# A change to a kernel

A Trainium2 kernel in raw Bass. Each change is traced through the code before it is run; then its result is given, and at the end why.

## The inputs

From the reference program:

~~~python
kernel_name = 'mk_decoder_preln_d1_seqx_r4_b41b0b'
~~~

The reference program's inputs, by name, type and shape:

~~~text
x: float32 [2, 512, 512]
ctx_2048: float32 [2, 1024, 512]
L0_attn_Wq: float32 [512, 512]
L0_attn_Wk: float32 [512, 512]
L0_attn_Wv: float32 [512, 512]
L0_attn_Wo: float32 [512, 512]
L0_attn_gamma: float32 [32]
L0_attn_beta: float32 [32]
L0_xattn_Wq: float32 [512, 512]
L0_xattn_bq: float32 [512]
L0_xattn_Wkv: float32 [512, 1024]
L0_xattn_bkv: float32 [1024]
L0_xattn_Wp: float32 [512, 512]
L0_xattn_bp: float32 [512]
L0_ffn_gate_w: float32 [8, 512]
L0_ffn_w1: float32 [8, 352, 512]
L0_ffn_w2: float32 [8, 352, 512]
L0_ffn_w3: float32 [8, 512, 352]
L0_ffn_sw1: float32 [704, 512]
L0_ffn_sw2: float32 [704, 512]
L0_ffn_sw3: float32 [512, 704]
~~~

## The kernel

This version passes the check below. Parts that the changes do not touch are left out, as marked.

~~~python
from contextlib import ExitStack
from math import log
import concourse.bass as bass
from concourse import mybir
F32 = mybir.dt.float32
# ... lines 6 to 12 stand in the diff
ACT = mybir.ActivationFunctionType
AX_X = mybir.AxisListType.X
ABSMAX = bass.bass_isa.ReduceOp.absmax
P = 128
B, S, C = 2, 512, 512
TOKENS = B * S
TT = TOKENS // P
H, D = 16, 32
CK = C // P
HG = C // P
GH = P // D
BT = S // P
KEYS = 2 * 1024
KT = KEYS // P
LN_EPS = 1e-05
ATT_EPS = 1e-05
MAGIC = 12582912.0
# ... lines 30 to 36 stand in the diff
def constants(nc, ctx):
    def sb(name, shape, dt):
        return ctx.enter_context(nc.sbuf_tensor(name, shape, dt))
    x_res = sb("x_res", [P, TT, C], F32)
    ident = sb("ident", [P, P], F32)
    ident_bf = sb("ident_bf", [P, P], BF16)
    ident16 = sb("ident16", [P, P], F16)
    mask = sb("mask", [P, P], F32)
    minus_half = sb("minus_half", [P, 2 * H], F32)
    minus_one = sb("minus_one", [P, H], F32)
    made = ctx.enter_context(nc.semaphore("const_made"))
    with nc.Block(no_gpsimd_drain=True) as block:
        @block.gpsimd
        def _(pool):
            nc.gpsimd.memset(minus_half[:, :], -0.5)
            nc.gpsimd.memset(minus_one[:, :], -1.0)
            nc.gpsimd.memset(ident[:, :], 0.0).then_inc(made, 1)
            nc.gpsimd.memset(mask[:, :], 1.0).then_inc(made, 1)
            pool.wait_ge(made, 2)
            nc.gpsimd.affine_select(out=ident[:, :], in_=ident[:, :], compare_op=ALU.not_equal, fill=1.0, base=0,
                                    pattern=[[-1, P]], channel_multiplier=1).then_inc(made, 1)
            nc.gpsimd.affine_select(out=mask[:, :], in_=mask[:, :], compare_op=ALU.is_ge, fill=0.0, base=0,
                                    pattern=[[1, P]], channel_multiplier=-1).then_inc(made, 1)
            pool.wait_ge(made, 4)
            nc.gpsimd.tensor_copy(ident_bf[:, :], ident[:, :]).then_inc(made, 1)
            nc.gpsimd.tensor_copy(ident16[:, :], ident[:, :]).then_inc(made, 1)
            pool.wait_ge(made, 6)
    return x_res, (ident, mask, minus_half, minus_one, ident16, ident_bf)
# ... lines 65 to 71 left out
def self_attention(nc, x_dram, w_dram, gamma_dram, beta_dram, ctxT_dram, raw0, raw0_in, wkv_dram, wkv_in, stage, x_res,
                   ident, mask, minus_half, slots_dram, mv_out):
    with ExitStack() as ctx:
        def sb(name, shape, dt):
            return ctx.enter_context(nc.sbuf_tensor(name, shape, dt))
        def psum(name, shape, dt):
            return ctx.enter_context(nc.psum_tensor(name, shape, dt))
        made = []
        def sem(name):
            made.append(ctx.enter_context(nc.semaphore("sa_" + name)))
            return made[-1]
        w_hi = sb("sa_w_hi", [P, 4, CK, C], F32R)
        w_lo = sb("sa_w_lo", [P, 4, CK, C], F32R)
        att = stage[:, :, :].rearrange("p (k h) n -> p k h n", k=BT)
        w_raw = att[:, :, :, :]
# ... lines 87 to 95 left out
        y = sb("sa_y", [P, 2, 2 * H, D], F32)
        sq = sb("sa_sq", [P, 2, 2 * H, D], F32)
# ... lines 98 to 104 left out
        ones = sb("sa_ones", [P, D], F32)
# ... lines 106 to 112 left out
        tb = [psum(f"sa_tb{i}", [P, 512], F32) for i in range(2)]
        pj = [psum(f"sa_pj{i}", [P, 512], F32) for i in range(2)]
        sc = [psum(f"sa_sc{i}", [P, 512], F32) for i in range(GH)]
# ... lines 116 to 119 left out
        w_in = [sem(f"w_in{i}") for i in range(5)]
# ... lines 121 to 146 left out
        av_ok = sem("av_ok")
# ... lines 148 to 152 left out
        out_read = sem("out_read")
# ... lines 154 to 162 left out
        ROUNDS = [slice(0, 1), slice(1, 2), slice(2, 4), slice(4, 6), slice(6, TT)]
# ... lines 164 to 197 left out
        def _(pool):
# ... lines 199 to 202 left out
            def power(r):
                pool.wait_ge(ve_ok, r + 1)
                tiles = ROUNDS[r]
# ... lines 206 to 233 left out
        def _(act):
# ... lines 235 to 260 left out
            def roots(n):
                act.wait_ge(vs_ok, n + 1)
                nc.scalar.activation(root[:, n % 2, 0:H], vsum[:, n % 2, 0:H], ACT.Sqrt, bias=eps[:, 0:1])
                nc.scalar.activation(root[:, n % 2, H:2 * H], vsum[:, n % 2, H:2 * H], ACT.Sqrt, bias=eps[:, 1:2],
                                     scale=1.0 / D).then_inc(root_ok, 1)
# ... lines 266 to 321 left out
        def _(v_):
# ... lines 323 to 327 left out
            def statistics(r):
                tiles = ROUNDS[r]
# ... lines 330 to 466 left out
        def _(pe):
# ... lines 468 to 511 left out
            def scores(step):
                n, part = step // PARTS, step % PARTS
                hg = n % HG
                if step * GH + GH > RING:
                    pe.wait_ge(att_ok, step * GH + GH - RING)
                for kt in ((0,), (1,), (2, 3))[part]:
                    for j in range(GH):
                        rows = slice(D * j, D * (j + 1))
                        ins = nc.tensor.matmul(ring[(step * GH + j) % RING][:, cols_of(kt)],
                                               kT[rows, hg, kt * P:(kt + 1) * P], qT[rows, hg, kt * P:S],
                                               start=True, stop=True, tile_position=(D * j, 0))
                        if kt != 2:
                            ins.then_inc(s_ok, 1)
            def values(step):
                n, part = step // PARTS, step % PARTS
                b, hg = n // HG, n % HG
                if part == 0 and hg:
                    pe.wait_ge(nd_read, 2 * n)
                for kt in ((0,), (1,), (2, 3))[part]:
                    pe.wait_ge(masked, n * BT + kt + 1)
                    for j in range(GH):
                        rows = slice(D * j, D * (j + 1))
                        nc.tensor.matmul(num[rows, kt * P:S], v[:, b * BT + kt, (hg * GH + j) * D:(hg * GH + j + 1) * D],
                                         spread(kt, j), start=(kt == 0), stop=(kt == BT - 1))
                    for j in range(GH):
                        rows = slice(D * j, D * (j + 1))
                        ins = nc.tensor.matmul(den[rows, kt * P:S], ones[:, :], spread(kt, j),
                                               start=(kt == 0), stop=(kt == BT - 1))
                    ins.then_inc(av_ok, 1)
# ... lines 541 to 605 left out
def at_least(n, first):
    return not isinstance(n, int) or n >= first
# ... lines 608 to 610 left out
def keys_values_queries(nc, ctxT_dram, raw0, raw0_in, wkv_in, wq_dram, wq_in, wq_views, bkv_dram, bq_dram, w_hi, w_lo, k_parts,
                        v_raw, v_step, v_rstep, x_res, mv, rstd, q_int, q_step, q_nstep, minus_half, ident, ident_bf):
    scale = float(D) ** -0.5
    wq_raw, wq_hi, wq_lo = wq_views
    with ExitStack() as ctx:
        def sb(name, shape, dt):
            return ctx.enter_context(nc.sbuf_tensor(name, shape, dt))
        def psum(name, shape, dt):
            return ctx.enter_context(nc.psum_tensor(name, shape, dt))
        def sem(name):
            return ctx.enter_context(nc.semaphore("ck_" + name))
# ... lines 622 to 625 left out
        bias = sb("ck_bias", [P, 2 * C], F32)
# ... lines 627 to 645 left out
        tr = [psum(f"ck_tr{i}", [3 * D, H, P], BF16) for i in range(2)]
# ... lines 647 to 649 left out
        whi_ok = sem("whi_ok")
        wlo_ok = sem("wlo_ok")
# ... lines 652 to 667 left out
        tr_read = sem("tr_read")
# ... lines 669 to 686 left out
        def tiles(engine, step_of):
# ... lines 688 to 696 left out
        def per_head(x):
            return x.unsqueeze(2).broadcast_to([P, H, D])
        def heads(x):
            return x.rearrange("p (h d) -> p h d", h=H)
        @block.sync
        def _(sp):
            def load(g, slot):
                sp.dma_start(raw[slot][:, :, :], ctxT[:, :, bass.ds(g * BLOCK_TILES * P, BLOCK_TILES * P)])\
                  .then_inc(raw_in[slot], 16)
            load(1, 1)
            sp.dma_start(bias[:, :], bkv_dram.partition_broadcast(P)).then_inc(b_in, 16)
# ... lines 708 to 715 left out
        def _(pool):
            def low_context(t, n):
                pool.wait_ge(chi_ok, n + 1)
                nc.gpsimd.tensor_tensor(c_lo[:, t % 2, :, :], raw_tile(t), c_hi[:, t % 2, :, :].bitcast(F32),
                                        ALU.subtract).then_inc(clo_ok, 1)
            def key_rests(u, n):
                pool.wait_ge(kint_ok, n + 1)
                if at_least(n, 1):
                    pool.wait_ge(rest_ok, n)
                nc.gpsimd.tensor_tensor(kq[:, :, :], kint[:, u, :, :], per_head(step[:, u, :]), ALU.mult).then_inc(kq_ok, 1)
                pool.wait_ge(hi_ok, n + 1)
                if at_least(n, 2):
                    pool.wait_ge(lo_ok, n - 1)
                nc.gpsimd.tensor_tensor(rest[:, u, :, :], kq[:, :, :], parts[:, u, :, 0, :], ALU.subtract).then_inc(rest_ok, 1)
            def norm(c):
                if c >= 2:
                    pool.wait_ge(zT_ok, c - 1)
                nc.gpsimd.tensor_scalar(z[:, c % 2, :], x_res[:, c, :], rstd[:, c:c + 1], shift[:, c:c + 1],
                                        ALU.mult, ALU.add).then_inc(z_ok, 1)
# ... lines 735 to 738 left out
            tiles(pool, step_of)
            pool.wait_ge(ve_ok, 2)
            nc.gpsimd.tensor_tensor(rstd[:, :], ve[:, :], minus_half[:, 0:TT], ALU.pow).then_inc(rstd_ok, 1)
            pool.wait_ge(rstd_ok, 1)
            nc.gpsimd.tensor_tensor(shift[:, :], nmean[:, :], rstd[:, :], ALU.mult).then_inc(rstd_ok, 1)
            pool.wait_ge(rstd_ok, 2)
            norm(0)
            key_rests(0, KT - 2)
            norm(1)
            key_rests(1, KT - 1)
            for c in range(2, TT):
                norm(c)
            pool.wait_ge(top_ok, TURNS)
            nc.gpsimd.partition_all_reduce(v_step[:, :], own_top[:, :], P, ABSMAX).then_inc(all_top, 1)
        @block.scalar
        def _(act):
            def high_context(t, n, turn):
                if t % BLOCK_TILES == 0:
                    act.wait_ge(raw_in[t // BLOCK_TILES], 16 * turn + 16)
                if at_least(n, 2):
                    act.wait_ge(v_ok, n - 1)
                nc.scalar.copy(c_hi[:, t % 2, :, :], raw_tile(t)).then_inc(chi_ok, 1)
            def high_weights(m, ks):
                act.wait_ge(wkv_in[m], 16)
# ... lines 763 to 769 stand in the diff
            def middle_keys(u, n):
                act.wait_ge(rest_ok, n + 1)
                nc.scalar.copy(parts[:, u, :, 1, :], rest[:, u, :, :]).then_inc(mid_ok, 1)
            def high_z(c):
                act.wait_ge(zT_ok, c + 1)
                if c < 2:
                    act.wait_ge(v_ok, KT - 1 + c)
                else:
                    act.wait_ge(pq_ok, c - 1)
                nc.scalar.copy(c_hi[:, c % 2, :, :], row_halves(vb[c % 2][:, :], CK)).then_inc(zhi_ok, 1)
            def triple(c):
                act.wait_ge(q1_ok, c + 1)
                act.wait_ge(tr_ok, KT + c - 1)
                nc.scalar.copy(parts[:, c % 2, :, :, :], q1[:, c % 2, :, :].unsqueeze(2).broadcast_to([P, H, 3, D]))\
                    .then_inc(q3_ok, 1)
            def keep_queries(c):
                act.wait_ge(tr_ok, KT + c + 1)
                nc.scalar.copy(q_int[0:3 * D, c, :, :], tr[c % 2][:, :, :]).then_inc(tr_read, 1)
            def step_of(t, n, turn):
                u = t % 2
                if not (isinstance(n, int) and n < 2):
# ... lines 791 to 796 left out
                if isinstance(n, int) and n == LOOP_TILES - 1:
                    act.wait_ge(wq_in, 16)
                    nc.scalar.copy(wq_hi[:, :, :], wq_raw[:, :, :]).then_inc(wq_hi_ok, 1)
            high_context(0, 0, 0)
            high_weights(0, slice(0, 2))
            high_weights(0, slice(2, 4))
            high_weights(1, slice(0, 4))
            high_context(1, 1, 0)
            tiles(act, step_of)
# ... lines 806 to 827 left out
        def _(v_):
            LINKS = 4
            def low_weights(m, ks, done):
                v_.wait_ge(whi_ok, done)
                nc.vector.tensor_tensor(w_lo[:, ks, m * C:(m + 1) * C], wkv_part(v_raw, m)[:, ks, :],
                                        w_hi[:, ks, m * C:(m + 1) * C].bitcast(F32), ALU.subtract).then_inc(wlo_ok, 1)
            def quantise_keys(u, n):
# ... lines 835 to 839 left out
                if at_least(n, 1):
                    v_.wait_ge(kint_ok, n)
                v_.wait_ge(k_ok, n + 1)
                nc.vector.tensor_tensor(kf[:, :, :], heads(kb[u][:, :]), heads(bias[:, 0:C]), ALU.add).then_inc(kf_ok, 1)
                v_.wait_ge(kf_ok, n + 1)
                link(nc.vector.tensor_reduce(rstep[:, :], kf[:, :, :], AX_X, ALU.max, apply_absolute_value=True))
                if at_least(n, 2):
                    v_.wait_ge(kq_ok, n - 1)
                link(nc.vector.tensor_scalar(step[:, u, :], rstep[:, :], 1.0 / QMAX, Q_FLOOR, ALU.mult, ALU.max))
                link(nc.vector.reciprocal(rstep[:, :], step[:, u, :]))
                link(nc.vector.tensor_tensor(kf[:, :, :], kf[:, :, :], per_head(rstep[:, :]), ALU.mult))
                nc.vector.tensor_scalar(kint[:, u, :, :], kf[:, :, :], MAGIC, MAGIC, ALU.add, ALU.subtract).then_inc(kint_ok, 1)
                assert links[0] == LINKS
            def values(u, n):
                v_.wait_ge(v_ok, n + 1)
                nc.vector.tensor_tensor(v_raw[:, bass.ds(n, 1), :].rearrange("p a c -> p (a c)"), vb[u][:, :],
                                        bias[:, C:2 * C], ALU.add).then_inc(vf_ok, 1)
            def low_keys(u, n):
                v_.wait_ge(mid_ok, n + 1)
                nc.vector.tensor_tensor(parts[:, u, :, 2, :], rest[:, u, :, :], parts[:, u, :, 1, :],
                                        ALU.subtract).then_inc(lo_ok, 1)
            def largest_of_turn(into, n, cols, made):
                nc.vector.tensor_reduce(into[:, cols], v_raw[:, bass.ds(n, LOOP_TILES), cols].rearrange("p t c -> p c t"),
                                        AX_X, ALU.max, apply_absolute_value=True).then_inc(made, 1)
            def keep_largest(turns, made):
                v_.wait_ge(turn_ok, made)
                v_.wait_ge(top_ok, turns)
                nc.vector.tensor_tensor(own_top[:, :], own_top[:, :], turn_top[:, :], ALU.max).then_inc(top_ok, 1)
            def statistics(n, done):
                nc.vector.bn_stats(stats[:, :], x_res[:, n, :]).then_inc(chain, 1)
                v_.wait_ge(chain, done + 1)
                nc.vector.bn_aggr(mv[:, n, :], stats[:, :]).then_inc(chain, 1)
                v_.wait_ge(chain, done + 2)
            def step_of(t, n, turn):
                u = t % 2
                quantise_keys(u, n)
                values(u, n)
                turn_done = t == LOOP_TILES - 1 and not (isinstance(n, int) and n == KT - 1)
                if turn_done:
                    v_.wait_ge(vf_ok, n + 1)
                    if not isinstance(n, int):
# ... lines 881 to 883 left out
                if turn_done:
                    if isinstance(n, int):
# ... lines 886 to 891 left out
                elif isinstance(n, int) and n == LAST:
                    nc.vector.tensor_scalar(ve[:, :], mv[:, :, 1], LN_EPS, None, ALU.add).then_inc(ve_ok, 1)
                    nc.vector.tensor_scalar(nmean[:, :], mv[:, :, 0], -1.0, None, ALU.mult).then_inc(ve_ok, 1)
                if isinstance(n, int) and LAST <= n < LAST + 2:
                    ks = slice(2 * (n - LAST), 2 * (n - LAST) + 2)
                    v_.wait_ge(wq_hi_ok, 1)
                    nc.vector.tensor_tensor(wq_lo[:, ks, :], wq_raw[:, ks, :], wq_hi[:, ks, :].bitcast(F32),
                                            ALU.subtract).then_inc(wq_lo_ok, 1)
# ... lines 900 to 903 left out
            def quantise_queries(c):
# ... lines 905 to 924 left out
                nc.vector.tensor_scalar(q1[:, c % 2, :, :], kf[:, :, :], MAGIC, MAGIC, ALU.add, ALU.subtract).then_inc(q1_ok, 1)
# ... lines 926 to 929 left out
            low_weights(0, slice(0, 2), 1)
            low_weights(0, slice(2, 4), 2)
            low_weights(1, slice(0, 4), 3)
            v_.wait_ge(b_in, 16)
            tiles(v_, step_of)
# ... lines 935 to 940 left out
            for c in range(1, TT):
                quantise_queries(c)
                if c <= HG:
# ... lines 944 to 946 left out
                    largest_of_turn(turn_top, LAST, slice((c - 1) * P, c * P), turn_ok)
# ... lines 948 to 950 left out
            nc.vector.tensor_scalar(v_step[:, :], v_step[:, :], 1.0 / QMAX, Q_FLOOR, ALU.mult, ALU.max).then_inc(all_top, 1)
            v_.wait_ge(all_top, 2)
            v_.wait_ge(zT_ok, TT)
            nc.vector.reciprocal(v_rstep, v_step[:, :]).then_inc(all_top, 1)
            v_.wait_ge(all_top, 3)
        @block.tensor
        def _(pe):
            def keys(u, n):
                pe.wait_ge(clo_ok, n + 1)
                if at_least(n, 2):
                    pe.wait_ge(kf_ok, n - 1)
                for k in range(CK):
                    for j, (a, w) in enumerate(((c_hi, w_hi), (c_lo, w_hi), (c_hi, w_lo))):
# ... lines 964 to 966 left out
            def first_keys():
                pe.wait_ge(chi_ok, 1)
                for j, (a, w) in enumerate(((c_hi, w_hi), (c_lo, w_hi), (c_hi, w_lo))):
                    if j == 1:
                        pe.wait_ge(clo_ok, 1)
                    for k in range(CK):
                        if j != 1 and k % 2 == 0:
                            pe.wait_ge((whi_ok, None, wlo_ok)[j], k // 2 + 1)
# ... lines 975 to 977 left out
            def values(u, n):
                if at_least(n, 2):
                    pe.wait_ge(vf_ok, n - 1)
                else:
                    pe.wait_ge(wlo_ok, 3)
                for k in range(CK):
                    for j, (a, w) in enumerate(((c_hi, w_hi), (c_lo, w_hi), (c_hi, w_lo))):
                        ins = nc.tensor.matmul(vb[u][:, :], a[:, u, k, :], w[:, k, C:2 * C],
                                               start=(k == 0 and j == 0), stop=(k == CK - 1 and j == 2))
                ins.then_inc(v_ok, 1)
            def turn(u, n):
                if at_least(n, 2):
                    pe.wait_ge(tr_read, n - 1)
                for h in range(H):
                    ins = nc.tensor.transpose(tr[u][:, h, :], parts[:, u, h, :, :].rearrange("p a d -> p (a d)"),
# ... lines 993 to 1021 left out
            def step_of(t, n, turn):
                u = t % 2
                first = isinstance(n, int) and n == 0
                if first:
                    first_keys()
                else:
                    keys(u, n)
                if isinstance(n, int) and n == KT - 1:
                    turn_z(0)
                values(u, n)
                if there(n - 2, KT):
                    turn_keys(u, n - 2)
            tiles(pe, step_of)
            turn_z(1)
            for c in range(TT):
                queries(c)
                if c + 2 < TT:
                    turn_z(c + 2)
                if c < 2:
                    turn_keys(c, KT - 2 + c)
                else:
# ... lines 1043 to 1052 stand in the diff
        def psum(name, shape, dt):
            return ctx.enter_context(nc.psum_tensor(name, shape, dt))
        def sem(name):
            return ctx.enter_context(nc.semaphore("cs_" + name))
        top = sb("cs_top", [P, 2, 3], F32)
        top1 = sb("cs_top1", [P, 2], F32)
        step_now = sb("cs_step_now", [P, H], F32)
        nstep_now = sb("cs_nstep_now", [P, H], F32)
# ... lines 1061 to 1079 stand in the diff
        v_scaled = sem("v_scaled")
        v_done = sem("v_done")
        top_ok = sem("top_ok")
        low_heads = sem("low_heads")
        high_heads = sem("high_heads")
        sums_kept = sem("sums_kept")
        w_in = sem("w_in")
        whi_ok = sem("whi_ok")
        wlo_ok = sem("wlo_ok")
        xb_ok = sem("xb_ok")
# ... lines 1090 to 1095 stand in the diff
            with engine.Fori(0, TT - 1) as t:
                step(t, H - 1, t * H + H - 1)
# ... lines 1098 to 1117 stand in the diff
                nc.gpsimd.tensor_copy(step_now[:, heads], q_step[:, t, heads]).then_inc(ready, 1)
                nc.gpsimd.tensor_copy(nstep_now[:, heads], q_nstep[:, t, heads]).then_inc(ready, 1)
            def sums_of(t, heads, ready):
                nc.gpsimd.tensor_copy(z_sum[:, t, heads, :], z_now[:, heads, :]).then_inc(ready, 1)
            def next_low(t):
                pool.wait_ge(ea_ok, (t - 1) * H + HH)
                steps_of(t, slice(0, HH), low_heads)
                sums_of(t - 1, slice(0, HH), low_heads)
            def next_high(t):
# ... lines 1127 to 1217 stand in the diff
                    if at_least(n, 2):
# ... lines 1219 to 1280 stand in the diff
    with ExitStack() as ctx:
        def sb(name, shape, dt):
            return ctx.enter_context(nc.sbuf_tensor(name, shape, dt))
        k_parts = sb("k_parts", [3 * D, H, KEYS], BF16)
        v_step = sb("v_step", [P, C], F32)
        with nc.sbuf_tensor("wq_raw", [P, CK, C], F32) as wq_raw:
            pass
        with nc.sbuf_tensor("wq_lo", [P, CK, C], F32R) as wq_lo, nc.sbuf_tensor("wq_hi", [P, CK, C], F32R) as wq_hi:
            pass
        v_int = sb("v_int", [P, KT, C], F16)
        with nc.sbuf_tensor("wkv_hi", [P, CK, 2 * C], F32R) as w_hi, nc.sbuf_tensor("wkv_lo", [P, CK, 2 * C], F32R) as w_lo:
            pass
        q_int = sb("q_int", [3 * D, TT, H, P], BF16)
        q_step = sb("q_step", [P, TT, H], F32)
        q_nstep = sb("q_nstep", [P, TT, H], F32)
        v_rstep = raw0[:, :, :].rearrange("p k n -> p (k n)")[:, 0:C]
        wq_in = ctx.enter_context(nc.semaphore("wq_in"))
        keys_values_queries(nc, ctxT, raw0, raw0_in, wkv_in, wq, wq_in, (wq_raw, wq_hi, wq_lo), bkv, bq, w_hi, w_lo, k_parts, v_raw, v_step,
# ... lines 1299 to 1306 stand in the diff
        bias = sb("bias_p", [P, C], F32)
# ... lines 1308 to 1314 stand in the diff
    o = o_raw[:, t, :]
    heads = o.rearrange("p (h d) -> p h d", h=H)
    nc.gpsimd.tensor_tensor(p_step[:, t, :], z_sum[:, t, :, 0], z_sum[:, t, :, 1], ALU.add).then_inc(chain, 1)
    pool.wait_ge(chain, done + 1)
    nc.gpsimd.tensor_tensor(p_step[:, t, :], p_step[:, t, :], minus_one[:, :], ALU.pow).then_inc(chain, 1)
    pool.wait_ge(chain, done + 2)
    nc.gpsimd.tensor_scalar(p_step[:, t, :], p_step[:, t, :], Q_FLOOR, 0.0, ALU.max, ALU.add).then_inc(chain, 1)
    pool.wait_ge(chain, done + 3)
    nc.gpsimd.tensor_tensor(heads, heads, p_step[:, t, :].unsqueeze(2).broadcast_to([P, H, D]), ALU.mult).then_inc(chain, 1)
    pool.wait_ge(chain, done + 4)
    nc.gpsimd.tensor_tensor(o, o, v_step[:, :], ALU.mult).then_inc(chain, 1)
E_N, I_W = 8, 352
SHARED_W = 2 * I_W
SHARED = -(-SHARED_W // P)
GROUP = 2
FIRST = 2 * GROUP
RAW = 3
# ... lines 1332 to 1344 left out
def output_and_experts(nc, gate_dram, rank_dram, starts_dram, w_dram, experts_dram, slots_dram, y_dram, out_dram, x_res, mv,
                       rstd, ident, mask, minus_half, minus_one, late, raw_1, w_in):
    o_raw, z_sum, p_step, v_step, wp_hi, wp_lo = late
    with ExitStack() as ctx:
        def sb(name, shape, dt):
            return ctx.enter_context(nc.sbuf_tensor(name, shape, dt))
        def psum(name, shape, dt):
            return ctx.enter_context(nc.psum_tensor(name, shape, dt))
        def sem(name):
            return ctx.enter_context(nc.semaphore("ff_" + name))
        with ExitStack() as first_room:
            def first(name, shape, dt):
                return first_room.enter_context(nc.sbuf_tensor(name, shape, dt))
# ... lines 1358 to 1363 left out
            with nc.sbuf_tensor("co_o_hi", [P, 2, CK, P], F32R) as o_hi, nc.sbuf_tensor("co_o_lo", [P, 2, CK, P], F32R) as o_lo, \
                    nc.sbuf_tensor("co_stats", [P, 2, 6], F32) as stats, nc.sbuf_tensor("co_ve", [P, TT], F32) as ve:
# ... lines 1366 to 1391 left out
        with ExitStack() as last_room:
            def last(name, shape, dt):
                return last_room.enter_context(nc.sbuf_tensor(name, shape, dt))
# ... lines 1395 to 1440 left out
        py = [psum(f"ff_py{i}", [P, C], F32) for i in range(2)]
# ... lines 1442 to 1550 left out
        def _(act):
# ... lines 1552 to 1569 left out
            def turned(u):
# ... lines 1571 to 1689 left out
        def _(v_):
# ... lines 1691 to 1803 left out
            def turned(u):
# ... lines 1805 to 1870 left out
        def _(pe):
# ... lines 1872 to 1950 left out
            def down_part(c, t):
                tile = slice(t * P, (t + 1) * P)
                if rows_of(c) == P:
                    pairs = ((h_hi, dn_hi), (h_lo, dn_hi), (h_hi, dn_lo))
                else:
                    pairs = ((h_hi, dn_hi), (h_hi, dn_lo))
# ... lines 1957 to 2052 left out
def decoder_layer(nc, x, ctxT, wq, wk, wv, wo, gamma, beta, cwq, cbq, cwkv, cbkv, cwp, cbp,
                  gate, rank, starts, weights, experts, out):
    with ExitStack() as ctx:
        x_res, (ident, mask, minus_half, minus_one, ident16, ident_bf) = constants(nc, ctx)
# ... lines 2057 to 2060 left out
        wkv_in = [ctx.enter_context(nc.semaphore(f"wkv_in{m}")) for m in range(2)]
        raw0_in = ctx.enter_context(nc.semaphore("raw0_in"))
        ff_in = [ctx.enter_context(nc.semaphore(f"ff_w_in{i}")) for i in range(RAW)]
        with nc.sbuf_tensor("ff_first_experts", [P, LATE, EXPERT_W], F32), \
                nc.sbuf_tensor("ff_raw_1", [P, RAW, 3 * C], F32) as ff_raw:
            pass
        with nc.sbuf_tensor("stage", [P, KT, C], F32) as stage, \
                nc.sbuf_tensor("ck_raw0", [P, CK, BLOCK_TILES * P], F32) as raw0:
            used = self_attention(nc, x, (wq, wk, wv, wo), gamma, beta, ctxT, raw0, raw0_in, cwkv, wkv_in, stage, x_res,
# ... lines 2070 to 2096 left out
    both = np.concatenate([w[:, :, 0:TAIL] for w in last], axis=2).reshape(P, C)
# ... lines 2098 to 2107 left out
def kernel(**inputs):
# ... lines 2109 to 2113 left out
    for name, a in _arrays(inputs).items():
        arrays[f"in_{name}_dram"] = a
        args.append(nc.dram_tensor(f"in_{name}_dram", a.shape, mybir.dt.from_np(a.dtype), kind="ExternalInput").ap())
    args.append(nc.dram_tensor("out_dram", (TOKENS, C), F32, kind="ExternalOutput").ap())
# ... lines 2118 to 2120 left out
~~~

## The check

Each version is built for the chip and then run in the instruction-level simulator with its race detector on. The run must end, and the outputs must be finite and agree with the reference within bounds. A version can fail by a data race, a semaphore race, a deadlock, NaN or inf, wrong values, a read of memory that it has not written, or a refusal by the build. The simulator fills memory that was never written with NaN and refuses most reads of bytes that still belong to an earlier tile.

## Change 1, to the kernel above

~~~diff
--- before.py
+++ after.py
@@ -6,7 +6,7 @@
 F32R = mybir.dt.float32r
 BF16 = mybir.dt.bfloat16
 F16 = mybir.dt.float16
-I16 = mybir.dt.int16
+U8 = mybir.dt.uint8
 U32 = mybir.dt.uint32
 I32 = mybir.dt.int32
 ALU = mybir.AluOpType
@@ -30,7 +30,6 @@
 QMAX = 127.0
 PMAX = 255.0
 LN_PMAX = log(PMAX)
-P_UNIT = 2.0 ** 24
 Q_FLOOR = 1e-08
 def row_halves(ap, n):
     return ap.rearrange("p (n w) -> p n w", n=n)
@@ -763,7 +762,8 @@
                 nc.scalar.copy(w_hi[:, ks, m * C:(m + 1) * C], wkv_part(v_raw, m)[:, ks, :]).then_inc(whi_ok, 1)
             def keep_keys(u, n):
                 act.wait_ge(tr_ok, n + 1)
-                nc.scalar.copy(k_parts[0:3 * D, :, bass.ds(n * P, P)], tr[u][:, :, :]).then_inc(tr_read, 1)
+                pairs = k_parts[0:3 * D, :, :].rearrange("p h (c two) -> p h two c", two=2)
+                nc.scalar.copy(pairs[:, :, u, bass.ds((n - u) * (P // 2), P)], tr[u][:, :, :]).then_inc(tr_read, 1)
             def high_keys(u, n):
                 act.wait_ge(kq_ok, n + 1)
                 nc.scalar.copy(parts[:, u, :, 0, :], kq[:, :, :]).then_inc(hi_ok, 1)
@@ -1043,10 +1043,12 @@
                     turn_queries(c - 2)
             turn_queries(TT - 2)
             turn_queries(TT - 1)
-HALF = KEYS // 2
-HKT = KT // 2
+FRONT = 3 * 512
+BACK = KEYS - FRONT
+PAIR_TILES = KEYS // (2 * P)
+WORDS = KEYS // 4
 def cross_scores(nc, k_parts, v_raw, v_rstep, v_int, q_int, q_step, q_nstep, o_raw, z_sum, wp_dram, bp_dram, wp, ident16,
-                 p_int, pT, p_step, v_step, minus_one, x_res, used_before, ff_dram, ff_raw, ff_in):
+                 p_int, pairs, pT, p_step, v_step, minus_one, x_res, used_before, ff_dram, ff_raw, ff_in):
     with ExitStack() as ctx:
         def sb(name, shape, dt):
             return ctx.enter_context(nc.sbuf_tensor(name, shape, dt))
@@ -1061,19 +1063,17 @@
         z_now = sb("cs_z_now", [P, H, 2], F32)
         bias = sb("cs_bias", [P, 2], F32)
         table = sb("cs_table", [P, 1], F32)
-        s_a = [psum(f"cs_s_a{i}", [P, HALF], F32) for i in range(2)]
-        s_b = psum("cs_s_b", [P, HALF], F32)
-        tp = psum("cs_tp", [P, HKT, P], F16)
-        out = psum("cs_out0", [P, C], F32)
+        s_a = [psum(f"cs_s_a{i}", [P, FRONT], F32) for i in range(2)]
+        s_b = psum("cs_s_b", [P, BACK], F32)
+        turned = psum("cs_turned", [P, 512], F32)
         sa_ok = sem("sa_ok")
         sb_ok = sem("sb_ok")
         bias_ok = sem("bias_ok")
         ea_ok = sem("ea_ok")
         eb_ok = sem("eb_ok")
-        ta_ok = sem("ta_ok")
-        tb_ok = sem("tb_ok")
-        ra_ok = sem("ra_ok")
-        rb_ok = sem("rb_ok")
+        pairs_ok = sem("pairs_ok")
+        moved = sem("moved")
+        pT_ok = sem("pT_ok")
         av_ok = sem("av_ok")
         out_read = sem("out_read")
         max_ok = sem("max_ok")
@@ -1090,6 +1090,7 @@
         scaled = sem("scaled")
         block = ctx.enter_context(nc.Block(no_gpsimd_drain=True))
         UNITS = TT * H
+        LAG = 3
         def units(engine, step):
             for h in range(H - 1):
                 step(0, h, h)
@@ -1098,20 +1099,20 @@
                 for h in range(H - 1):
                     step(t + 1, h, t * H + H + h)
             step(TT - 1, H - 1, UNITS - 1)
-            for n in range(UNITS, UNITS + 2):
+            for n in range(UNITS, UNITS + LAG + 1):
                 step(TT, n - UNITS, n)
         def exists(n):
             return not isinstance(n, int) or 0 <= n < UNITS
         w_raw, w_hi, w_lo, bias_p = wp
+        HH = H // 2
         @block.sync
         def _(sp):
             sp.wait_ge(v_done, H)
             sp.dma_start(w_raw, wp_dram.rearrange("(k p) n -> p k n", p=P)).then_inc(w_in, 16)
             sp.dma_start(bias_p[:, :], bp_dram.partition_broadcast(P)).then_inc(w_in, 16)
-            sp.wait_ge(wlo_ok, 1)
+            sp.wait_ge(wlo_ok, CK)
             for c in range(RAW):
                 sp.dma_start(ff_raw[:, c, :], ff_dram[c, :, :]).then_inc(ff_in[c], 16)
-        HH = H // 2
         @block.gpsimd
         def _(pool):
             def steps_of(t, heads, ready):
@@ -1127,91 +1128,123 @@
                 pool.wait_ge(ea_ok, t * H)
                 steps_of(t, slice(HH, H), high_heads)
                 sums_of(t - 1, slice(HH, H), high_heads)
-            steps_of(0, slice(0, HH), low_heads)
-            steps_of(0, slice(HH, H), high_heads)
-            for h in range(H):
-                if h == H - 2:
-                    next_low(1)
+            def quantise_values(h):
                 of_head = v_raw[:, :, h * D:(h + 1) * D]
                 nc.gpsimd.tensor_tensor(of_head, of_head, v_rstep[:, h * D:(h + 1) * D].unsqueeze(1).broadcast_to([P, KT, D]),
                                         ALU.mult).then_inc(v_scaled, 1)
-                pool.wait_ge(v_scaled, 2 * h + 1)
-                nc.gpsimd.tensor_scalar(of_head, of_head, 1.0, MAGIC, ALU.mult, ALU.add).then_inc(v_scaled, 1)
-                pool.wait_ge(v_scaled, 2 * h + 2)
-                nc.gpsimd.tensor_scalar(v_int[:, :, h * D:(h + 1) * D], of_head, -MAGIC, 1.0, ALU.add, ALU.mult)\
+                pool.wait_ge(v_scaled, h + 1)
+                nc.gpsimd.tensor_scalar(v_int[:, :, h * D:(h + 1) * D], of_head, MAGIC, MAGIC, ALU.add, ALU.subtract)\
                     .then_inc(v_done, 1)
-            next_high(1)
-            pool.wait_ge(w_in, 32)
-            nc.gpsimd.tensor_copy(w_hi[:, :, :], w_raw).then_inc(whi_ok, 1)
-            pool.wait_ge(whi_ok, 1)
-            nc.gpsimd.tensor_tensor(w_lo[:, :, :], w_raw, w_hi[:, :, :].bitcast(F32), ALU.subtract).then_inc(wlo_ok, 1)
-            for t in range(TT):
+            def unpack(n):
+                keys = pairs[:, n % 2, :].bitcast(U8).rearrange("p (b q two) -> p two b q", b=PAIR_TILES, two=2)
+                tiles = pT[:, n % 2, :, :].rearrange("p (b two) q -> p two b q", two=2)
+                pool.wait_ge(moved, n + 1)
+                if n >= 2:
+                    pool.wait_ge(av_ok, n - 1)
+                for r in range(2):
+                    nc.gpsimd.tensor_copy(tiles[:, r, :, :], keys[:, r, :, :]).then_inc(pT_ok, 1)
+            def split_weights(k):
+                if k == 0:
+                    pool.wait_ge(w_in, 32)
+                nc.gpsimd.tensor_copy(w_hi[:, k, :], w_raw[:, k, :]).then_inc(whi_ok, 1)
+            def weight_rests(k):
+                pool.wait_ge(whi_ok, k + 1)
+                nc.gpsimd.tensor_tensor(w_lo[:, k, :], w_raw[:, k, :], w_hi[:, k, :].bitcast(F32), ALU.subtract).then_inc(wlo_ok, 1)
+            def add_bias(t):
                 nc.gpsimd.tensor_tensor(x_res[:, t, :], x_res[:, t, :], bias_p[:, :], ALU.add).then_inc(xb_ok, 1)
+            def scale(t, i):
+                done = 5 * t
+                o = o_raw[:, t, :]
+                heads = o.rearrange("p (h d) -> p h d", h=H)
+                if i:
+                    pool.wait_ge(scaled, done + i)
+                if i == 0:
+                    pool.wait_ge(low_heads, 2 + 3 * (t + 1))
+                    pool.wait_ge(high_heads, 2 + 3 * (t + 1))
+                    ins = nc.gpsimd.tensor_tensor(p_step[:, t, :], z_sum[:, t, :, 0], z_sum[:, t, :, 1], ALU.add)
+                elif i == 1:
+                    ins = nc.gpsimd.tensor_tensor(p_step[:, t, :], p_step[:, t, :], minus_one[:, :], ALU.pow)
+                elif i == 2:
+                    ins = nc.gpsimd.tensor_scalar(p_step[:, t, :], p_step[:, t, :], Q_FLOOR, 0.0, ALU.max, ALU.add)
+                elif i == 3:
+                    pool.wait_ge(out_read, H * (t + 1))
+                    ins = nc.gpsimd.tensor_tensor(heads, heads, p_step[:, t, :].unsqueeze(2).broadcast_to([P, H, D]), ALU.mult)
+                else:
+                    ins = nc.gpsimd.tensor_tensor(o, o, v_step[:, :], ALU.mult)
+                ins.then_inc(scaled, 1)
+            steps_of(0, slice(0, HH), low_heads)
+            steps_of(0, slice(HH, H), high_heads)
+            quantise_values(0)
+            quantise_values(1)
+            for n in range(UNITS):
+                t, h = n // H, n % H
+                if n + 2 < H:
+                    quantise_values(n + 2)
+                if h == 10 and t + 1 < TT:
+                    next_low(t + 1)
+                if h == 0 and t:
+                    next_high(t)
+                if 2 <= h < 7 and t:
+                    scale(t - 1, h - 2)
+                if t == 1 and 7 <= h < 7 + CK:
+                    split_weights(h - 7)
+                    weight_rests(h - 7)
+                if t == 2 and h >= H // 2:
+                    add_bias(h - H // 2)
+                unpack(n)
             for s in used_before:
                 nc.gpsimd.sem_clear(range(s, s + 1))
-            for t in range(TT - 1):
-                if t:
-                    next_high(t + 1)
-                pool.wait_ge(low_heads, 2 + 3 * (t + 1))
-                pool.wait_ge(high_heads, 2 + 3 * (t + 1))
-                pool.wait_ge(out_read, t + 1)
-                scale_output(nc, pool, t, scaled, 5 * t, o_raw, z_sum, p_step, v_step, minus_one)
-                if t + 2 < TT:
-                    next_low(t + 2)
             pool.wait_ge(scaled, 5 * (TT - 1))
+            pool.wait_ge(xb_ok, TT)
+            pool.wait_ge(wlo_ok, CK)
             pool.wait_ge(ea_ok, UNITS)
             sums_of(TT - 1, slice(0, H), sums_kept)
             pool.wait_ge(sums_kept, 1)
-            pool.wait_ge(xb_ok, TT)
-            pool.wait_ge(wlo_ok, 1)
         @block.scalar
         def _(act):
-            def keep_outputs(t, n):
-                act.wait_ge(av_ok, n - 1)
-                nc.scalar.mul(o_raw[:, t - 1, :], out[:, :], P_UNIT).then_inc(out_read, 1)
             def step(t, h, n):
-                if not exists(n):
-                    if h == 1:
-                        keep_outputs(t, n)
-                    return
                 u = h % 2
-                if h == 0:
-                    act.wait_ge(low_heads, 3 * t + 2)
-                if h == HH:
-                    act.wait_ge(high_heads, 3 * t + 2)
-                for half, s, made, used in ((1, s_b, eb_ok, tb_ok), (0, s_a[u], ea_ok, ta_ok)):
-                    if half:
-                        act.wait_ge(bias_ok, n + 1)
+                if exists(n):
+                    if h == 0:
+                        act.wait_ge(low_heads, 3 * t + 2)
+                    if h == HH:
+                        act.wait_ge(high_heads, 3 * t + 2)
+                    act.wait_ge(bias_ok, n + 1)
                     if at_least(n, 2):
-                        act.wait_ge(used, n - 1)
-                    nc.scalar.activation(p_int[:, u, half * HALF:(half + 1) * HALF], s[:, :], ACT.Exp,
-                                         bias=bias[:, u:u + 1], scale=step_now[:, h:h + 1],
-                                         accum_out=z_now[:, h, half:half + 1]).then_inc(made, 1)
-                act.wait_ge(tb_ok, n + 1)
-                if at_least(n, 2):
-                    act.wait_ge(av_ok, n - 1)
-                nc.scalar.copy(pT[:, u, HKT:KT, :].rearrange("p k q -> p (k q)").bitcast(I32),
-                               tp[:, :, :].rearrange("p k q -> p (k q)").bitcast(I32)).then_inc(rb_ok, 1)
-                if h == 1 and at_least(n, H):
-                    keep_outputs(t, n)
+                        act.wait_ge(pairs_ok, n - 1)
+                    nc.scalar.activation(p_int[:, u, FRONT:KEYS], s_b[:, :], ACT.Exp, bias=bias[:, u:u + 1],
+                                         scale=step_now[:, h:h + 1], accum_out=z_now[:, h, 1:2]).then_inc(eb_ok, 1)
+                    nc.scalar.activation(p_int[:, u, 0:FRONT], s_a[u][:, :], ACT.Exp, bias=bias[:, u:u + 1],
+                                         scale=step_now[:, h:h + 1], accum_out=z_now[:, h, 0:1]).then_inc(ea_ok, 1)
+                if at_least(n, 1) and exists(n - 1):
+                    act.wait_ge(pairs_ok, n)
+                    if at_least(n, 3):
+                        act.wait_ge(pT_ok, 2 * n - 4)
+                    nc.scalar.copy(pairs[:, 1 - u, :], turned[:, :].bitcast(I32)).then_inc(moved, 1)
             nc.scalar.activation(table[:, :], ident16[:, 0:1], ACT.Exp)
             units(act, step)
         @block.vector
         def _(v_):
-            def max_a(u, n):
-                v_.wait_ge(sa_ok, n + 1)
-                nc.vector.tensor_reduce(top[:, u, 0:1], s_a[u][:, :], AX_X, ALU.max).then_inc(max_ok, 1)
             def step(t, h, n):
                 u = h % 2
+                if exists(n):
+                    v_.wait_ge(sa_ok, 2 * n + 1)
+                    nc.vector.tensor_reduce(top[:, u, 0:1], s_a[u][:, 0:512], AX_X, ALU.max).then_inc(max_ok, 1)
+                    v_.wait_ge(sa_ok, 2 * n + 2)
+                    nc.vector.tensor_reduce(top[:, u, 1:2], s_a[u][:, 512:FRONT], AX_X, ALU.max).then_inc(max_ok, 1)
+                if at_least(n, LAG + 1) and exists(n - LAG - 1):
+                    head = (h - LAG - 1) % H
+                    tile = t if h > LAG else t - 1
+                    v_.wait_ge(av_ok, n - LAG)
+                    nc.vector.tensor_scalar(o_raw[:, tile, head * D:(head + 1) * D], turned[:, 0:D], 1.0, None,
+                                            ALU.mult).then_inc(out_read, 1)
                 if exists(n):
                     if h == 0:
                         v_.wait_ge(low_heads, 3 * t + 2)
                     if h == HH:
                         v_.wait_ge(high_heads, 3 * t + 2)
-                    for c in range(2):
-                        v_.wait_ge(sb_ok, 2 * n + c + 1)
-                        nc.vector.tensor_reduce(top[:, u, 1 + c:2 + c], s_b[:, c * 512:(c + 1) * 512], AX_X,
-                                                ALU.max).then_inc(max_ok, 1)
+                    v_.wait_ge(sb_ok, n + 1)
+                    nc.vector.tensor_reduce(top[:, u, 2:3], s_b[:, :], AX_X, ALU.max).then_inc(max_ok, 1)
                     v_.wait_ge(max_ok, 3 * n + 3)
                     nc.vector.tensor_reduce(top1[:, u:u + 1], top[:, u, :], AX_X, ALU.max).then_inc(top_ok, 1)
                     v_.wait_ge(top_ok, n + 1)
@@ -1219,62 +1252,56 @@
                         v_.wait_ge(ea_ok, n - 1)
                     nc.vector.tensor_scalar(bias[:, u:u + 1], top1[:, u:u + 1], nstep_now[:, h:h + 1], LN_PMAX,
                                             ALU.mult, ALU.add).then_inc(bias_ok, 1)
-                if exists(n + 1):
-                    max_a(1 - u, n + 1)
-                if at_least(n, 1) and exists(n - 1):
-                    v_.wait_ge(ta_ok, n)
-                    if at_least(n, 3):
-                        v_.wait_ge(av_ok, n - 2)
-                    nc.vector.tensor_copy(pT[:, 1 - u, 0:HKT, :], tp[:, :, :].bitcast(I16)).then_inc(ra_ok, 1)
-            max_a(0, 0)
             units(v_, step)
         @block.tensor
         def _(pe):
-            def scores(t, h, s, half, made, each_bank=False):
-                for c in range(2):
-                    keys = half * HALF + c * 512
-                    ins = nc.tensor.matmul(s[:, c * 512:(c + 1) * 512], q_int[0:3 * D, t, h, :],
-                                           k_parts[0:3 * D, h, keys:keys + 512], start=True, stop=True)
-                    if each_bank or c == 1:
-                        ins.then_inc(made, 1)
-            def transposes(u, half, made):
-                for k in range(HKT):
-                    key = (half * HKT + k) * P
-                    ins = nc.tensor.transpose(tp[:, k, :], p_int[:, u, key:key + P].bitcast(F16), ident16[:, :])
-                ins.then_inc(made, 1)
+            def scores_a(t, h, u):
+                for c in range(FRONT // 512):
+                    ins = nc.tensor.matmul(s_a[u][:, c * 512:(c + 1) * 512], q_int[0:3 * D, t, h, :],
+                                           k_parts[0:3 * D, h, c * 512:(c + 1) * 512], start=True, stop=True)
+                    if c != 1:
+                        ins.then_inc(sa_ok, 1)
+            def scores_b(t, h):
+                nc.tensor.matmul(s_b[:, :], q_int[0:3 * D, t, h, :], k_parts[0:3 * D, h, FRONT:KEYS], start=True,
+                                 stop=True).then_inc(sb_ok, 1)
+            def values(t, h, n):
+                head = (h - LAG) % H
+                pe.wait_ge(moved, n - 1 if exists(n - 2) else UNITS)
+                if not exists(n - 1):
+                    pe.wait_ge(out_read, n - LAG)
+                pe.wait_ge(pT_ok, 2 * (n - LAG) + 2)
+                if isinstance(t, int) and (t == 0 or t == 1 and h < LAG) or head >= H - LAG:
+                    pe.wait_ge(v_done, head + 1)
+                for k in range(KT):
+                    ins = nc.tensor.matmul(turned[:, 0:D], pT[:, (h - LAG) % 2, k, :],
+                                           v_int[:, k, head * D:(head + 1) * D], start=(k == 0), stop=(k == KT - 1))
+                ins.then_inc(av_ok, 1)
+            def transposes(u):
+                for k in range(PAIR_TILES):
+                    ins = nc.tensor.transpose(turned[:, k * (P // 2):(k + 1) * (P // 2)].bitcast(F16),
+                                              p_int[:, u, 2 * k * P:2 * (k + 1) * P].bitcast(F16), ident16[:, :])
+                ins.then_inc(pairs_ok, 1)
             def step(t, h, n):
                 u = h % 2
-                before = at_least(n, 1) and exists(n - 1)
-                if exists(n):
-                    if at_least(n, 1):
-                        pe.wait_ge(eb_ok, n)
-                    scores(t, h, s_b, 1, sb_ok, each_bank=True)
-                if before:
-                    pe.wait_ge(eb_ok, n)
+                following = exists(n + 1)
+                next_t, next_h = t + (h + 1) // H, (h + 1) % H
+                if at_least(n, 1) and exists(n - 1):
+                    pe.wait_ge(ea_ok, n)
+                if following:
+                    scores_a(next_t, next_h, 1 - u)
+                if at_least(n, LAG) and exists(n - LAG):
+                    values(t, h, n)
+                if following:
+                    pe.wait_ge(eb_ok, n + 1)
+                    scores_b(next_t, next_h)
+                if at_least(n, 1) and exists(n - 1):
                     if at_least(n, 2):
-                        pe.wait_ge(ra_ok, n - 1)
-                    transposes(1 - u, 1, tb_ok)
-                if exists(n + 1):
-                    if at_least(n, 1):
-                        pe.wait_ge(ea_ok, n)
-                    scores(t + (h + 1) // H, (h + 1) % H, s_a[1 - u], 0, sa_ok)
-                if at_least(n, 2):
-                    head = (h - 2) % H
-                    pe.wait_ge(ra_ok, n - 1)
-                    pe.wait_ge(rb_ok, n - 1)
-                    if isinstance(t, int) and t == 0 or head >= H - 3:
-                        pe.wait_ge(v_done, head + 1)
-                    if head == 0 and at_least(n, H):
-                        pe.wait_ge(out_read, t)
-                    for k in range(KT):
-                        ins = nc.tensor.matmul(out[:, head * D:(head + 1) * D], pT[:, u, k, :].bitcast(F16),
-                                               v_int[:, k, head * D:(head + 1) * D], start=(k == 0), stop=(k == KT - 1))
-                    ins.then_inc(av_ok, 1)
-                if before:
-                    pe.wait_ge(ea_ok, n)
-                    pe.wait_ge(rb_ok, n)
-                    transposes(1 - u, 0, ta_ok)
-            scores(0, 0, s_a[0], 0, sa_ok)
+                        pe.wait_ge(moved, n - 1)
+                    if at_least(n, LAG):
+                        pe.wait_ge(out_read, n - LAG + 1)
+                    transposes(1 - u)
+            scores_a(0, 0, 0)
+            scores_b(0, 0)
             units(pe, step)
 def cross_attention(nc, wq, bq, ctxT, raw0, raw0_in, wkv_in, bkv, wp, bp, v_raw, x_res, mv, rstd, ident, minus_half,
                     minus_one, ident16, ident_bf, used, ff_dram, ff_raw, ff_in):
@@ -1299,8 +1326,9 @@
                             v_rstep, x_res, mv, rstd, q_int, q_step, q_nstep, minus_half, ident, ident_bf)
         o_raw = v_raw[:, 0:TT, :]
         w_raw = v_raw[:, TT:TT + CK, :]
-        p_int = sb("cs_p_int", [P, 2, KEYS], I16)
-        pT = sb("cs_pT", [P, 2, KT, P], I16)
+        p_int = sb("cs_p_int", [P, 2, KEYS], U8)
+        pairs = sb("cs_pairs", [P, 2, WORDS], I32)
+        pT = sb("cs_pT", [P, 2, KT, P], F16)
         sb("cs_gap", [P, 2 * P], F32)
         w_hi = sb("wp_hi", [P, CK, C], F32R)
         w_lo = sb("wp_lo", [P, CK, C], F32R)
@@ -1308,7 +1336,7 @@
         z_sum = sb("z_sum", [P, TT, H, 2], F32)
         p_step = sb("p_step", [P, TT, H], F32)
         cross_scores(nc, k_parts, v_raw, v_rstep, v_int, q_int, q_step, q_nstep, o_raw, z_sum, wp, bp,
-                     (w_raw, w_hi, w_lo, bias), ident16, p_int, pT, p_step, v_step, minus_one, x_res, used,
+                     (w_raw, w_hi, w_lo, bias), ident16, p_int, pairs, pT, p_step, v_step, minus_one, x_res, used,
                      ff_dram, ff_raw, ff_in)
         return o_raw, z_sum, p_step, v_step, w_hi, w_lo
 def scale_output(nc, pool, t, chain, done, o_raw, z_sum, p_step, v_step, minus_one):
~~~

### Trace

1. Hunks in order.
- Names: `I16` becomes `U8`; `P_UNIT` goes.
- `keep_keys`: writes `k_parts` interleaved by tile pair.
- Constants: `FRONT`=1536, `BACK`=512, `PAIR_TILES`=8, `WORDS`=512.
- PSUM: `s_a` 2x[P,1536], `s_b` [P,512], `turned` [P,512]. Semaphores `pairs_ok`, `moved`, `pT_ok` replace the ta/tb/ra/rb four.
- `units`: `LAG`=3, four tail steps. Sync: `wlo_ok` >= CK.
- Pool: value quantising, unpacking, weight split, bias and scaling interleaved.
- ACT: u8 exponentials, int32 copy of `turned`. DVE: maxima, output reads. PE: new order.
- SBUF: `p_int` U8, new `pairs`, `pT` F16.

2. Space. PSUM is 2x3 + 1 + 1 = 8 banks, exactly full. SBUF per partition: `p_int` goes from 8192 to 4096 bytes, `pairs` adds 4096, and `pT` stays 8192. The sum and the later offsets are unchanged, so the overlap with `ff_raw` is as before.

3. Is the key order preserved? For tile n with u = n%2, row i lands at 2*((n-u)*64+i)+u. Tile 0 row 5 goes to 10, tile 1 row 5 to 11, and tile 15 row 127 to 2*(896+127)+1 = 2047. Transposing 256 bytes as 128 halfwords puts both bytes on partition i. The unpack view `(b q two)` sends byte r of block b to tile 2b+r. This matches `v_int[:, k, :]`. Maximum and sum do not depend on the order.

4. `turned` has three users. At PE step n: `values` waits `moved` >= n-1, so the transposes of unit n-2 have been read. Then transposes of n-1 wait `out_read` >= n-2, so the output of unit n-3 has been read. At n=3: values(0) waits moved>=2 and pT_ok>=2, and transposes(2) wait out_read>=1, which DVE gives at its step 4. DVE step 4 first needs sa_ok 9 and 10, from `scores_a` of unit 4, issued earlier in PE step 3. There is no cycle.

5. ACT at step n: exponentials wait `pairs_ok` >= n-1, so unit n-2's slot of `p_int` is free. The copy waits pairs_ok>=n and pT_ok>=2n-4, so unit n-3 is unpacked from the same slot. With n=20 the copy needs 36, which is unpack(17). `unpack(n)` waits av_ok>=n-1, so unit n-2 no longer uses the `pT` slot. Both hold.

6. Tail, UNITS=128. PE at 128: values(125), transposes(127), pairs_ok 128. At 129: moved>=128, out_read>=126, values(126). At 130: out_read>=127, values(127). DVE at steps 128 to 131 reads units 124 to 127; h=3 gives head 15 and tile TT-1. ACT copies unit 127 at step 128. Counts close.

7. Scores. `scores_a(n+1)` follows ea_ok>=n, so unit n-1 has left that buffer. `scores_b(n+1)` follows eb_ok>=n+1. Increments at c=0 and c=2 give 2n+1 and 2n+2. DVE reads bank 0 while PE writes banks 1 and 2, so no bank is shared.

8. Does `v_done` cover head 12? In tile 0 the integer steps reach n=14, head 11. Step 15 lies in the Fori with head 12, and `head >= H - LAG` is 12>=13, false. The wait is absent. Still, pT_ok>=26 comes from unpack(12), while head 12 was quantised before unpack(10) on the same Pool queue. Each Q7 core works in order and an instruction completes only when all cores have, so unpack(12) completing implies the write. The same argument covers DVE writing `o_raw` over `v_raw`.

9. Pool interleaving. `next_low(t+1)` at h=10 waits ea_ok>=16t+8; `next_high(t)` at h=0 waits 16t. ACT reaches either without a later unpack. low_heads becomes 2+3t as required. Scale stage 3 at h=5 waits out_read>=16t, given at DVE step 16t+3, which needs unpacks only up to about 16t. scaled reaches 35. Bias adds give 8; weight splits at n=23 to 26 give 4, after the DMA that v_done 16 (issued at n=13) releases.

10. The transpose treats byte pairs as F16. Every row holds a 255 at its maximum; in the high byte this is 0xFFxx, a NaN pattern. The Trainium skill's PSUM page says transposes write the input dtype uncast, which suggests bits move. It does not say how NaN patterns fare in the simulator. This stays a risk of E.

11. The copy out: `nc.scalar.copy(pairs[:, 1 - u, :], turned[:, :].bitcast(I32))`. What is the size of a word? In the removed code a word held two 16-bit values up to 255: at most 255*65537 = 16711935, below 2^24 = 16777216, exact in fp32. Now a word has four arbitrary bytes. The ScalarE page of the Trainium skill gives that engine's compute as FP32 internal. An example word 0x40302011 = 1076895761 lies between 2^30 and 2^31, where fp32 steps by 128. It becomes 0x40302000, and the low byte 17 turns into 0. With top byte 0x10 the step is 32, with 0x01 it is 2.

12. Consequence of step 11. The low byte is the weight of an even query for a key of an even tile. It is rounded to a coarse multiple, or carries into the next byte, whenever the top byte is sizeable. `z_now` sums the unrounded exponentials, so nothing compensates. Results stay finite but attention outputs shift on even queries. No second path restores the bytes. Were same-dtype integer copies passed as raw bits, the path would be exact; no printed line or page states that for ScalarE.

13. Remaining: the fused `MAGIC` add and subtract matches the form used on DVE. The factor `P_UNIT` is rightly gone since `pT` holds real F16 numbers up to 255. GpSimd touches no PSUM. PSUM transpose outputs have unit step and even count.

14. Weighing: synchronisation closes, with the head 12 wait saved by Pool order. Of the faults, the int32 word through ScalarE's fp32 path comes on every schedule and would give finite wrong values. The NaN patterns in the transpose are second. The forecast is wrong values, with real doubt because a raw-bit copy would make this version pass.

Verdict before the run: it gives wrong values (chance of passing: 45 in 100).

### Result

The version passed the check. It also gave the right result on a Trainium2 chip.

## Why change 1 passed

A near version failed with a data race:

~~~text
PsumBankConflict: PSUM bank conflict (core 0): PE WRITE(cs_turned) and the earlier DVE READ(cs_turned) both use PSUM bank 7, partitions 0-31, and nothing orders them: the earlier instruction is DVE instruction #1153 and engine PE is only synchronized with DVE instructions through #1152.
Prior Instruction I-5575 : DVE TensorScalarPtr wait:S[cs_av_ok]>=127 out=[dt.float32@stage_set+4032:[[8192, 128], [1, 32]]] in=[dt.float32@cs_turned_set:[[512, 128], [1, 32]], 1] op0=AluOpType.mult reverse0=False op1=AluOpType.bypass reverse1=False apply_transpose=False is_tensor_scalar_addr=False is_scalar_tensor_tensor=False is_tensor_tensor_scan=False negate_second_output=False  update:S[cs_out_read]++1
[cut]
~~~

From that version to this one:

~~~diff
--- before.py
+++ after.py
@@ -7,5 +7,4 @@
 BF16 = mybir.dt.bfloat16
 F16 = mybir.dt.float16
-I16 = mybir.dt.int16
 U8 = mybir.dt.uint8
 U32 = mybir.dt.uint32
@@ -1268,5 +1267,7 @@
             def values(t, h, n):
                 head = (h - LAG) % H
-                pe.wait_ge(moved, n - LAG + 2 if exists(n - LAG + 1) else UNITS)
+                pe.wait_ge(moved, n - 1 if exists(n - 2) else UNITS)
+                if not exists(n - 1):
+                    pe.wait_ge(out_read, n - LAG)
                 pe.wait_ge(pT_ok, 2 * (n - LAG) + 2)
                 if isinstance(t, int) and (t == 0 or t == 1 and h < LAG) or head >= H - LAG:
~~~

The weak place is the end of the pipeline, where `turned` holds both transposes and head outputs. In steady state the PE's `transposes` wait `out_read` >= n-LAG+1 protects it, and the next `values` follows on the same queue. At n=128 `transposes` runs last, for unit 127, after `out_read` >= 126. At n=129 and 130 only `values` writes.

At n=130 `values` writes unit 127's output. DVE may still be reading unit 126's, under `av_ok` >= 127. Only `if not exists(n - 1): pe.wait_ge(out_read, n - LAG)` orders them, by asking for 127. At n=129 it asks for 126, already met.

The near version lacked that wait. Its `moved` test was written differently but has the same value, since n-LAG+2 is n-1. Its message names a DVE read waiting `cs_av_ok` >= 127. The output offset 4032 is 7*512 + 14*32: tile 7, head 14, unit 126. The PE was synchronised only through the DVE instruction before it. The message prints no id for the PE write, but in the code only `values` of unit 127 comes later.

The deciding rule is in the message, and the Trainium skill's page "PSUM — Partial Sum Buffer" agrees: two engines may not use one bank and quadrant at once.

The trace in hindsight. Step 11 went wrong, and steps 12 and 14 and the verdict built on it: "It becomes 0x40302000, and the low byte 17 turns into 0". It took "FP32 internal" to cover `nc.scalar.copy(pairs[:, 1 - u, :], turned[:, :].bitcast(I32))`. The source and destination of that copy are both I32, and step 12 itself left the raw-bit case open. The clue before the run was that every consumer, `bitcast(U8)` and then `unpack`, needs all four bytes intact. That shows intent and does not prove the rule.

The simulator and chip passes show results within bounds. Byte-exact copying is the likely reading, since neither run compared the bytes of `pairs`. The old bound of 16711935 was computed correctly but could not decide the new case.

Step 10's NaN risk did not appear either; the uncast transpose it cited is the likely reason. Step 6 printed the right wait, `out_read` >= 127, but "Counts close" did not say that it is the only order between the read of unit 126 and the write of unit 127.

To carry over. When two producers on one engine share a PSUM bank and only one waits for the reader, run the pipeline's tail by hand to where that one has stopped. Treat a general "FP32 internal" line as an open question for a same-dtype int32 copy, not as proof of rounding.
